# Splitting the shared transpose PSUM bank into an fp32 half and an fp16 half, with the tensor, scalar and vector steps reordered and their semaphore waits rewritten

A Trainium2 kernel in raw Bass, reviewed for correctness before it was run.

## The reference

~~~python
import numpy as np
import jax
import jax.numpy as jnp
def _softmax(x, axis=-1):
    return jax.nn.softmax(x, axis=axis)
def _gelu(x):
    return jax.nn.gelu(x, approximate=True)
def _silu(x):
    return jax.nn.silu(x)
def _sigmoid(x):
    return jax.nn.sigmoid(x)
def _layernorm(x, axis=-1, eps=1e-05):
    m = jnp.mean(x, axis=axis, keepdims=True)
    v = jnp.var(x, axis=axis, keepdims=True)
    return (x - m) / jnp.sqrt(v + eps)
def _scatter_add(tgt, idx, src, axis=0):
    return tgt.at[idx].add(src)
def _segment_sum(src, seg, n):
    return jax.ops.segment_sum(src, seg, n)
kernel_name = 'mk_prb_d1_jaxref_r4_421ae0'
def setup_inputs(seed: int=0):
    np.random.seed(seed)
    _w = jnp.asarray
    def _L0_attn_setup():
        import jax, jax.numpy as jnp
        import numpy as np
        D_MODEL = 256
        N_HEADS = 16
        HEAD_DIM = D_MODEL // N_HEADS
        BUCKET = 64
        key = jax.random.key(seed)
        k1, k2, k3 = jax.random.split(key, 3)
        B, T = (4, 1024)
        x = jax.random.normal(k1, (B, T, D_MODEL), dtype=jnp.float32)
        W_qkv = jax.random.normal(k2, (3 * D_MODEL, D_MODEL), dtype=jnp.float32) * D_MODEL ** (-0.5)
        W_out = jax.random.normal(k3, (D_MODEL, D_MODEL), dtype=jnp.float32) * D_MODEL ** (-0.5)
        return {'x': x, 'W_qkv': W_qkv, 'W_out': W_out}
    _L0_attn_in = _L0_attn_setup()
    def _L0_ffn_setup():
        import jax, jax.numpy as jnp
        import numpy as np
        BLOCK = 16
        _GRID = jnp.array([0.0, 0.5, 1.0, 1.5, 2.0, 3.0, 4.0, 6.0], dtype=jnp.float32)
        _MID = jnp.array([0.25, 0.75, 1.25, 1.75, 2.5, 3.5, 5.0], dtype=jnp.float32)
        def fp4_quant_dequant(x):
            shape = x.shape
            xb = x.reshape(shape[:-1] + (shape[-1] // BLOCK, BLOCK))
            scale = jnp.max(jnp.abs(xb), axis=-1, keepdims=True) / 6.0
            scale = jnp.maximum(scale, jnp.float32(1e-12))
            xn = xb / scale
            idx = jnp.searchsorted(_MID, jnp.abs(xn))
            q = _GRID[idx] * jnp.sign(xn) * scale
            return q.reshape(shape)
        def fp4_linear(x, w):
            xq = fp4_quant_dequant(x)
            wq = fp4_quant_dequant(w)
            return jnp.einsum('bsk,nk->bsn', xq, wq)
        key = jax.random.key(seed)
        k1, k2, k3, k4 = jax.random.split(key, 4)
        H, I = (256, 704)
        x = jax.random.normal(k1, (4, 1024, H), dtype=jnp.float32)
        w_gate = jax.random.normal(k2, (I, H), dtype=jnp.float32) * 0.02
        w_up = jax.random.normal(k3, (I, H), dtype=jnp.float32) * 0.02
        w_down = jax.random.normal(k4, (H, I), dtype=jnp.float32) * 0.02
        return {'x': x, 'w_gate': w_gate, 'w_up': w_up, 'w_down': w_down}
    _L0_ffn_in = _L0_ffn_setup()
    _d = {'L0_attn_x': _L0_attn_in['x'], 'L0_attn_W_qkv': _L0_attn_in['W_qkv'], 'L0_attn_W_out': _L0_attn_in['W_out'], 'L0_ffn_w_gate': _L0_ffn_in['w_gate'], 'L0_ffn_w_up': _L0_ffn_in['w_up'], 'L0_ffn_w_down': _L0_ffn_in['w_down']}
    _x0 = _d['L0_attn_x']
    _d['L0_attn_x'] = jax.random.normal(jax.random.fold_in(jax.random.key(seed), 1), (8, 2048, 256), dtype=_x0.dtype)
    del _x0
    return _d
def reference(L0_attn_x, L0_attn_W_qkv, L0_attn_W_out, L0_ffn_w_gate, L0_ffn_w_up, L0_ffn_w_down):
    def _L0_attn_ref(x, W_qkv, W_out):
        import jax, jax.numpy as jnp
        import numpy as np
        D_MODEL = 256
        N_HEADS = 16
        HEAD_DIM = D_MODEL // N_HEADS
        BUCKET = 64
        B, T, _ = x.shape
        qkv = x @ W_qkv.T
        qkv = qkv.reshape(B, T, 3 * N_HEADS, HEAD_DIM).transpose(0, 2, 1, 3)
        q, k, v = jnp.split(qkv, 3, axis=1)
        q = jax.nn.softmax(q, axis=-1) * HEAD_DIM ** (-0.5)
        k = jnp.exp(k)
        n = T // BUCKET
        bucket = lambda t: t.reshape(B, N_HEADS, n, BUCKET, HEAD_DIM)
        b_q, b_k, b_v = (bucket(q), bucket(k), bucket(v))
        b_k_sum = jnp.sum(b_k, axis=-2)
        b_k_cumsum = jnp.cumsum(b_k_sum, axis=-2)
        b_k_cumsum = jnp.pad(b_k_cumsum, ((0, 0), (0, 0), (1, 0), (0, 0)))[:, :, :-1]
        context = jnp.einsum('bhnsd,bhnse->bhnde', b_k, b_v)
        context = jnp.cumsum(context, axis=-3)
        context = jnp.pad(context, ((0, 0), (0, 0), (1, 0), (0, 0), (0, 0)))[:, :, :-1]
        den = jnp.einsum('bhnsd,bhnd->bhns', b_q, b_k_cumsum)
        D_inv = 1.0 / jnp.maximum(den, 1e-06)
        attn = jnp.einsum('bhnsd,bhnde,bhns->bhnse', b_q, context, D_inv)
        xo = attn.reshape(B, N_HEADS, T, HEAD_DIM)
        xo = xo.transpose(0, 2, 1, 3).reshape(B, T, D_MODEL)
        return xo @ W_out.T
    def _L0_ffn_ref(x, w_gate, w_up, w_down):
        import jax, jax.numpy as jnp
        import numpy as np
        BLOCK = 16
        _GRID = jnp.array([0.0, 0.5, 1.0, 1.5, 2.0, 3.0, 4.0, 6.0], dtype=jnp.float32)
        _MID = jnp.array([0.25, 0.75, 1.25, 1.75, 2.5, 3.5, 5.0], dtype=jnp.float32)
        def fp4_quant_dequant(x):
            shape = x.shape
            xb = x.reshape(shape[:-1] + (shape[-1] // BLOCK, BLOCK))
            scale = jnp.max(jnp.abs(xb), axis=-1, keepdims=True) / 6.0
            scale = jnp.maximum(scale, jnp.float32(1e-12))
            xn = xb / scale
            idx = jnp.searchsorted(_MID, jnp.abs(xn))
            q = _GRID[idx] * jnp.sign(xn) * scale
            return q.reshape(shape)
        def fp4_linear(x, w):
            xq = fp4_quant_dequant(x)
            wq = fp4_quant_dequant(w)
            return jnp.einsum('bsk,nk->bsn', xq, wq)
        gate = fp4_linear(x, w_gate)
        y = fp4_linear(x, w_up)
        h = jax.nn.silu(gate) * y
        return fp4_linear(h, w_down)
    x = L0_attn_x
    xn = _layernorm(x, axis=-1)
    x = x + _L0_attn_ref(xn, L0_attn_W_qkv, L0_attn_W_out) + _L0_ffn_ref(xn, L0_ffn_w_gate, L0_ffn_w_up, L0_ffn_w_down)
    return x
_drawn_inputs = setup_inputs
def setup_inputs(seed=0):
    import zlib
    import numpy as np
    out = dict(_drawn_inputs(seed))
    spreads = {}
    factors = {}
    for name, (base, spread) in spreads.items():
        noise = np.random.default_rng([zlib.crc32(name.encode()), seed]).standard_normal(out[name].shape)
        drawn = base * np.exp(spread * noise) if base else spread * noise
        out[name] = jnp.asarray(drawn.astype(out[name].dtype))
    for name, factor in factors.items():
        out[name] = (out[name] * factor).astype(out[name].dtype)
    return out
~~~

## The kernel before

This version passed the check below.

Parts that the change does not touch are left out, as marked.

~~~python
import concourse.bass as bass
from concourse import mybir
from contextlib import ExitStack
def linear_attention_fp4_ffn_block(nc, x, wqkv_t, wout_t, wgate, wup, wdown, out):
    fp32, fp16, bf16, i32, u16 = mybir.dt.float32, mybir.dt.float16, mybir.dt.bfloat16, mybir.dt.int32, mybir.dt.uint16
    ALU = mybir.AluOpType
    ACT = mybir.ActivationFunctionType
    AX = mybir.AxisListType
    ABSMAX = bass.bass_isa.ReduceOp.absmax
    P = 128
    NTOK, D = x.shape
    NT = NTOK // P
    NP = NT // 2
    HEADS, HD = 16, 16
    BUCKET = 64
    SEQ = 2048
    SEQ_TILES = SEQ // BUCKET
    KC = D // P
    HG = 2
    HH = HEADS // (2 * HG)
    VW = HH * HD
    CW = VW + HH
    SW = CW + HH
    F = wgate.shape[0]
    FH = F // 2
    BL = 16
    XB, FB = D // BL, F // BL
    HT = 2 * F // P
    FC = F // P
    FR = F - FC * P
    WR = 8
    WP = F // WR
    XS = 2.0 ** 11
    EPS = 1e-5
    SIX = 1.0 / 6.0
    TINY = 1e-12
    MSQ = float((0.185 * 2.0 ** 22) ** 0.5)
    MROUND = 563.0 * 8192.0 + 4096.0
    SIX_TIE = SIX * (1.0 + 2.5 * 2.0 ** -23)
    TIE = 1.0 - 2.0 ** -22
    UNTIE = 1.0 - 2.5 * 2.0 ** -23
    GRID16 = 1.5 * 2.0 ** 32
    XCH = 8
    STORE_LAG = 4
    MATRICES = (("gate", WP, WR * D), ("up", WP, WR * D), ("down", P, KC * F))
    ctx = ExitStack()
    with ctx:
        def sb(name, shape, dt=fp32):
            return ctx.enter_context(nc.sbuf_tensor(name, shape, dt))
        def pb(name):
            return ctx.enter_context(nc.psum_tensor(name, [P, 512], fp32))
        def sem(name):
            return ctx.enter_context(nc.semaphore(name))
# ... lines 54 to 57 left out
        raw_down = sb("raw_down", [P, KC, F])
        w_qkv = sb("w_qkv", [P, 2, KC, 3 * D], fp16)
        w_out = sb("w_out", [P, 2, KC, D], fp16)
        w_gate = sb("w_gate", [P, 2, KC, F], fp16)
        w_up = sb("w_up", [P, 2, KC, F], fp16)
        w_down_cat = sb("w_down_cat", [P, HT, D], fp16)
        w_down_lo = sb("w_down_lo", [P, FC + 1, D], fp16)
        mat_val = [w[:, :, :].rearrange("p c n -> p (c n)") for w in (raw_gate, raw_up, raw_down)]
        mat_mid = [sb(f"{name}_mid", [rows, width]) for name, rows, width in MATRICES]
        mat_mag = [sb(f"{name}_mag", [rows, width], bf16) for name, rows, width in MATRICES]
        q_rows = sb("q_rows", [P, 2, 2, WR * D], fp16)
        q_flat = q_rows[:, :, :, :].rearrange("p m s k -> p (m s k)")
        q_cols = sb("q_cols", [P, KC, 3 * F], fp16)
        wblk = sb("wblk", [P, 3, 4, WR * XB])
        amax = sb("amax", [P, 5])
# ... lines 73 to 81 left out
        ident32 = sb("ident32", [P, P])
        ident16 = sb("ident16", [P, P], fp16)
        minus16 = sb("minus16", [P, P], fp16)
        mask = sb("mask", [P, 2, CW])
        zeros16 = sb("zeros16", [P, 2 * HG * CW], fp16)
        neg_half = sb("neg_half", [P, 1])
        var_mul = sb("var_mul", [P, 1])
# ... lines 89 to 97 left out
        xn = sb("xn", [P, 2, D])
        xnt = sb("xnt", [P, 2, 2, D], fp16)
        qmax = sb("qmax", [P, 2, HEADS])
        qsh = sb("qsh", [P, 2, D])
# ... lines 102 to 104 left out
        vaug = sb("vaug", [P, 2, HG, 2, 2, CW])
        snap = sb("snap", [P, HG, 2, 2, SW])
        dz = sb("dz", [P, 2 * HG, 2 * HH])
        dmx = sb("dmx", [P, 2 * HG, HH])
        drec = sb("drec", [P, 2 * HG, HH])
        att = sb("att", [P, 2, D])
        att_t = sb("att_t", [P, 2, 2, D], fp16)
        xblk = sb("xblk", [P, 3, XB])
        xs_hi = sb("xs_hi", [P, 2 * XB], bf16)
        xs_lo = sb("xs_lo", [P, 2 * XB], fp16)
        xv = sb("xv", [P, D])
        xw = sb("xw", [P, D], u16)
        xu = sb("xu", [P, D], fp16)
        xq = sb("xq", [P, D], u16)
        xq_s = sb("xq_s", [P, 2, 2, D], fp16)
        xqt = sb("xqt", [P, 2, 2, D], fp16)
        th = sb("th", [P, 2, FH])
        ga = sb("ga", [P, 2, FH])
        h = sb("h", [P, 2, F])
        hblk = sb("hblk", [P, 3, FB])
        hrow = sb("hrow", [P, 3, 1])
        hs_hi = sb("hs_hi", [P, 2 * FB], bf16)
        hs_lo = sb("hs_lo", [P, 2 * FB], fp16)
        c_row = sb("c_row", [P, 2, 1])
        hv = sb("hv", [P, F])
        hw = sb("hw", [P, F], u16)
        hu = sb("hu", [P, F], fp16)
        hq = sb("hq", [P, F], u16)
        hq_s = q_flat[:, 0:4 * F].rearrange("p (t k) -> p t k", t=2)
        hqt = q_flat[:, 4 * F:4 * F + 2 * HT * P].rearrange("p (t m k) -> p t m k", t=2, k=P)
        osum = sb("osum", [P, 2, D])
        unit = [[pb("unit0a"), pb("unit0b")], [pb("unit1a"), pb("unit1b")]]
        ctxp = pb("ctxp")
        nump = pb("nump")
        outp = pb("outp")
        trp = pb("trp")
        prep_banks = [nump, outp, *unit[1]]
        tr32 = trp[:, 0:2 * P]
        tr16 = trp[:, 0:2 * P].bitcast(fp16)
        attp, downp = outp[:, 0:D], outp[:, D:2 * D]
        w_in = [sem(f"{name}_in") for name in ("gate", "up", "down", "qkv", "out")]
        x_in = sem("x_in")
        x_out = sem("x_out")
        pool_zero = sem("pool_zero")
        consts = sem("consts")
        minus_ready = sem("minus_ready")
        w_max = sem("w_max")
        factors = sem("factors")
        mat_step = [sem(f"{name}_step") for name, _, _ in MATRICES]
        mat_magic = [sem(f"{name}_magic") for name, _, _ in MATRICES]
        mat_hi = [sem(f"{name}_hi") for name, _, _ in MATRICES]
        mat_lo = [sem(f"{name}_lo") for name, _, _ in MATRICES]
        proj_hi = sem("proj_hi")
        proj_lo = sem("proj_lo")
        prep_tr = sem("prep_tr")
        prep_ev = sem("prep_ev")
        mean_done = sem("mean_done")
        squares_done = sem("squares_done")
        rstd_step = sem("rstd_step")
        xn_done = sem("xn_done")
        xnt_tr = sem("xnt_tr")
        xnt_split = sem("xnt_split")
        xnt_less = sem("xnt_less")
        qkv_done = sem("qkv_done")
        q_max = sem("q_max")
        q_shift = sem("q_shift")
        q_exp = sem("q_exp")
        kv_done = sem("kv_done")
        qt_tr = sem("qt_tr")
        qt_done = sem("qt_done")
        ctx_done = sem("ctx_done")
        snap_done = sem("snap_done")
        num_done = sem("num_done")
        att_step = sem("att_step")
        att_tr = sem("att_tr")
        att_split = sem("att_split")
        att_less = sem("att_less")
        xq_step = sem("xq_step")
        xq_round = sem("xq_round")
        xq_tr = sem("xq_tr")
        xqt_done = sem("xqt_done")
        gu_done = sem("gu_done")
        tanh_done = sem("tanh_done")
# ... lines 188 to 190 left out
        hq_tr = sem("hq_tr")
        hqt_done = sem("hqt_done")
        c_row_done = sem("c_row_done")
        proj_done = sem("proj_done")
# ... lines 195 to 214 left out
        def _(sp):
# ... lines 216 to 225 left out
            SP_N = SEQ_TILES // 2
# ... lines 227 to 260 left out
        def _(pool):
# ... lines 262 to 268 left out
            pool.wait_ge(pool_zero, 7)
            nc.gpsimd.affine_select(out=ident32[:, :], in_=ident32[:, :], compare_op=ALU.not_equal, fill=1.0,
                                    base=0, pattern=[[-1, P]], channel_multiplier=1).then_inc(pool_zero, 1)
            for i, (cols, pat) in enumerate(((mask[:, :, 0:VW].rearrange("p f (h e) -> p f h e", e=HD), [[-VW, 2], [-HD, HH], [0, HD]]),
                                             (mask[:, :, VW:CW], [[-VW, 2], [-HD, HH]]))):
                nc.gpsimd.affine_select(out=cols, in_=cols, compare_op=ALU.is_ge, fill=0.0, base=0,
                                        pattern=pat, channel_multiplier=1).then_inc(pool_zero, 1)
                pool.wait_ge(pool_zero, 9 + 2 * i)
                nc.gpsimd.affine_select(out=cols, in_=cols, compare_op=ALU.is_ge, fill=0.0, base=HD - 1,
                                        pattern=[[-step, n] for step, n in pat], channel_multiplier=-1).then_inc(pool_zero, 1)
            pool.wait_ge(pool_zero, 12)
# ... lines 280 to 308 left out
            def step(n, d):
                k, par, odd = 2 * n + d, d, 1 - d
                rstd_of(k + 4, par)
            step(-2, 0)
# ... lines 313 to 335 left out
        def _(act):
# ... lines 337 to 343 left out
            def copy_rows(m):
                for part in range(2):
                    for c in range(KC):
                        i = m * 4 + part * 2 + c
                        act.wait_ge(prep_tr, i + 1)
                        src = prep_banks[i % 4][:, :].bitcast(fp16)[:, 0:F]
                        nc.scalar.activation((w_gate, w_up)[m][:, part, c, :].rearrange("k (p r) -> k r p", r=WR),
                                             src.rearrange("k (r p) -> k r p", r=WR), ACT.Copy).then_inc(prep_ev, 1)
# ... lines 352 to 385 left out
            def normalise(n, d):
                if not is_tile(2 * n + d):
                    return
                nc.scalar.activation(xn[:, d % 2, :], xring[:, (n + d // 2) % XCH, d % 2, :], ACT.Identity,
                                     bias=shift[:, d % 2, :], scale=rstd[:, d % 2, :]).then_inc(xn_done, 1)
            def split_xnt(t, par, part):
                if not is_tile(t):
                    return
                act.wait_ge((xnt_tr, xnt_less)[part], after(t))
                if part == 0 and begun(t - 2):
                    act.wait_ge(qkv_done, after(t - 2))
                nc.scalar.activation(xnt[:, par, part, :], tr32, ACT.Copy).then_inc(xnt_split, 1)
            def exp_k(t, par):
                if not is_tile(t):
                    return
# ... lines 401 to 409 left out
            def exp_q(t, par):
# ... lines 411 to 415 left out
                nc.scalar.activation(qexp[:, par, :], qsh[:, par, :], ACT.Exp, scale=c_q[:, :]).then_inc(q_exp, 1)
            def copy_qt(t, par):
                if not is_tile(t):
                    return
                act.wait_ge(qt_tr, after(t))
                if begun(t - 2):
                    act.wait_ge(num_done, after(t - 2))
                nc.scalar.activation(qt[:, par, :], tr32, ACT.Copy).then_inc(qt_done, 1)
            def split_att(t, par, part):
                if not is_tile(t):
                    return
                act.wait_ge((att_tr, att_less)[part], after(t))
                if part == 0 and begun(t - 2):
                    act.wait_ge(proj_done, after(t - 2))
                nc.scalar.activation(att_t[:, par, part, :], tr32, ACT.Copy).then_inc(att_split, 1)
            def copy_xqt(t, par):
                if not is_tile(t):
                    return
                act.wait_ge(xq_tr, after(t))
                if begun(t - 2):
                    act.wait_ge(gu_done, after(t - 2, 2))
                nc.scalar.activation(xqt[:, par, :, :], tr16.rearrange("p (s k) -> p s k", s=2), ACT.Copy)\
                    .then_inc(xqt_done, 1)
            def tanh_gate(t, half, par):
                if not is_tile(t):
                    return
                act.wait_ge(gu_done, after(t, 2, half + 1))
                if begun(t - 1):
                    act.wait_ge(ga_done, after(t - 1, 2, half + 1))
                nc.scalar.activation(th[:, half, :], unit[(par + half) % 2][0][:, 0:FH], ACT.Tanh, scale=c_g[:, :])\
                    .then_inc(tanh_done, 1)
            def copy_hqt(t, par, fill):
                if not is_tile(t):
                    return
                m0, m1 = 4 * fill, min(4 * fill + 4, HT)
                act.wait_ge(hq_tr, after(t, 3, fill + 1))
                if begun(t - 2):
                    act.wait_ge(proj_done, after(t - 2))
                nc.scalar.activation(hqt[:, par, m0:m1, :], tr16[:, 0:(m1 - m0) * P]
                                     .rearrange("p (m k) -> p m k", k=P), ACT.Copy).then_inc(hqt_done, 1)
            def step(n, d):
                k, par, odd = 2 * n + d, d, 1 - d
                copy_hqt(k - 2, par, 0)
                split_att(k - 1, odd, 0)
                exp_k(k + 1, odd)
                split_att(k - 1, odd, 1)
                copy_hqt(k - 2, par, 1)
                copy_hqt(k - 2, par, 2)
                exp_q(k + 1, odd)
                tanh_gate(k, 0, par)
                split_xnt(k + 2, par, 0)
                normalise_waits(k + 3)
                mean_waits(n, d + 4)
                tanh_gate(k, 1, par)
                split_xnt(k + 2, par, 1)
                copy_qt(k + 1, odd)
                normalise(n, d + 3)
                mean_of(n, d + 4)
                squares_wait(k + 4)
                copy_xqt(k + 1, odd)
                squares_of(n, d + 4)
            magic_w(0)
            magic_w(1)
            step(-2, 0)
            step(-2, 1)
            for n, (w, dst) in enumerate(((raw_qkv, w_qkv), (raw_out, w_out))):
                act.wait_ge(factors, 8)
                nc.scalar.activation(dst[:, 0, :, :], w[:, :, :], ACT.Copy, scale=wscale[:, n:n + 1]).then_inc(proj_hi, 1)
                nc.scalar.activation(w[:, :, :], w[:, :, :], ACT.Copy, scale=wscale[:, n:n + 1]).then_inc(proj_hi, 1)
            step(-1, 0)
            high_rows(0)
            magic_w(2)
            copy_rows(0)
            high_rows(1)
            act.wait_ge(factors, 11)
            step(-1, 1)
            copy_rows(1)
            for i, (dst, parts) in enumerate(((w_down_cat[:, 0:4, :], P), (w_down_cat[:, 4:8, :], P),
                                              (w_down_cat[:, 8:11, :], P), (w_down_lo[:, 0:4, :], P),
                                              (w_down_lo[:, 4:5, :], P), (w_down_lo[0:FR, 5:6, :], FR))):
                act.wait_ge(prep_tr, 8 + i + 1)
                src = prep_banks[i % 4][:, :].bitcast(fp16)[0:parts, 0:dst.shape[1] * D]
                nc.scalar.activation(dst, src.rearrange("k (m n) -> k m n", n=D), ACT.Copy).then_inc(prep_ev, 1)
            for n in range(0, 2):
                for d in range(2):
                    step(n, d)
            with act.Fori(2, NP - 2) as n:
                for d in range(2):
                    step(n, d)
            for n in range(NP - 2, NP + 2):
                for d in range(2):
                    step(n, d)
        @block.vector
        def _(dve):
            def each(m, ap):
                return ap.rearrange("p (r j b) -> p r j b", j=BL, b=(XB, XB, FB)[m])
            def per_block(m, i):
                _, rows, width = MATRICES[m]
# ... lines 514 to 718 left out
            def scale_h(t, par, part):
# ... lines 720 to 723 left out
                if begun(t - 2):
                    dve.wait_ge(hq_tr, after(t - 2, 3))
                nc.vector.tensor_tensor(rows(hq_s[:, par, part * F:(part + 1) * F]), rows(hq[:, :].bitcast(fp16)),
                                        over_pairs((hs_hi, hs_lo)[part][:, :]), ALU.mult).then_inc(hq_step, 1)
            def scale_x(t, par):
                if not is_tile(t):
                    return
                rows = lambda ap: ap.rearrange("p (o c) -> p o c", c=2 * XB)
                dve.wait_ge(xq_round, after(t, 3))
                dve.wait_ge(xq_step, after(t, 8, 5))
                if begun(t - 2):
                    dve.wait_ge(xq_tr, after(t - 2))
                nc.vector.tensor_tensor(rows(xq_s[:, par, 0, :]), rows(xq[:, :].bitcast(fp16)), over_pairs(xs_hi[:, :]), ALU.mult)\
                    .then_inc(xq_step, 1)
                nc.vector.tensor_tensor(rows(xq_s[:, par, 1, :]), rows(xq[:, :].bitcast(fp16)), over_pairs(xs_lo[:, :]), ALU.mult)\
                    .then_inc(xq_step, 1)
            def row_factor(t, par):
                if not is_tile(t):
                    return
                dve.wait_ge(hq_step, after(t, 14, 7))
                nc.vector.scalar_tensor_tensor(hs_lo[:, :].rearrange("p (b i) -> p b i", i=2), twice(hblk[:, 1, :]), hrow[:, 2, :],
                                               hs_hi[:, :].rearrange("p (b i) -> p b i", i=2), ALU.mult,
                                               ALU.subtract).then_inc(hq_step, 1)
                if begun(t - 2):
                    dve.wait_ge(o_step, after(t - 2, 2))
                nc.vector.tensor_scalar(c_row[:, par, :], hrow[:, 1, :], c_d[:, :], None, ALU.mult)\
                    .then_inc(c_row_done, 1)
            def add_up(n, d, part):
                t = 2 * n + d
                if not is_tile(t):
                    return
                here = xring[:, (n + d // 2) % XCH, d % 2, :]
                if part == 0:
                    dve.wait_ge(proj_done, after(t))
                    if begun(t - 2):
                        dve.wait_ge(o_step, after(t - 2, 2))
                    nc.vector.scalar_tensor_tensor(osum[:, d % 2, :], attp, c_o[:, :], here, ALU.mult, ALU.add)\
                        .then_inc(o_step, 1)
                else:
                    dve.wait_ge(o_step, after(t, 2, 1))
                    dve.wait_ge(c_row_done, after(t))
                    nc.vector.scalar_tensor_tensor(here, downp, c_row[:, d % 2, :], osum[:, d % 2, :], ALU.mult,
                                                   ALU.add).then_inc(o_step, 1)
            def step(n, d):
                k, par, odd = 2 * n + d, d, 1 - d
                block_max_x(k + 2, par)
                scale_x(k + 1, odd)
                block_max_h(k - 1, odd)
                block_scales(k - 1, odd, k + 2, par)
                max_q(k + 1, odd)
                over_scales_h(k - 1, odd)
                shift_q(k + 1, odd)
                add_up(n, d - 3, 0)
                round_h(k - 1, 0)
                over_scales_x(k + 2, par)
                round_h(k - 1, 1)
                add_up(n, d - 3, 1)
                round_h(k - 1, 2)
                gate_h(k, 0, par)
                row_factor(k - 1, odd)
                round_x(k + 2, 0)
                times_up(k, 0, par)
                round_x(k + 2, 1)
                attention(k, par, 0)
                scale_h(k - 1, odd, 0)
                scale_h(k - 1, odd, 1)
                round_x(k + 2, 2)
                attention(k, par, 1)
                snapshot(k + 1)
                attention(k, par, 2)
                gate_h(k, 1, par)
                attention(k, par, 3)
                times_up(k, 1, par)
            nc.vector.memset(amax[:, :], 0.0).then_inc(w_max, 1)
            block_max_w(0)
            block_max_w(1)
            for i in range(3):
                scales_w(0, i)
                scales_w(1, i)
            over_scales_w(0)
            over_scales_w(1)
            dve.wait_ge(w_max, 1)
            dve.wait_ge(w_in[3], 16)
            nc.vector.tensor_reduce(amax[:, 0:1], raw_qkv[:, :, :].rearrange("p c n -> p (c n)"), AX.X, ALU.max,
                                    apply_absolute_value=True).then_inc(w_max, 1)
# ... lines 809 to 846 left out
            dve.wait_ge(mat_step[2], 9)
            down = [mat_mid[2][:, c * F:(c + 1) * F].rearrange("p (o i b) -> p o b i", i=2, b=FB) for c in range(KC)]
            cols = lambda c, i: q_cols[:, c, i * F:(i + 1) * F].rearrange("p (o b i) -> p o b i", i=2, b=FB)
            for i in range(2):
                for c in range(KC):
                    nc.vector.tensor_copy(cols(c, i), down[c]).then_inc(mat_hi[2], 1)
            dve.wait_ge(mat_hi[2], KC)
            for c in range(KC):
                nc.vector.tensor_tensor(cols(c, 2), down[c], cols(c, 0), ALU.subtract).then_inc(mat_lo[2], 1)
            dve.wait_ge(factors, 11)
            for n in range(0, 2):
                for d in range(2):
                    step(n, d)
            with dve.Fori(2, NP - 2) as n:
                for d in range(2):
                    step(n, d)
            for n in range(NP - 2, NP + 2):
                for d in range(2):
                    step(n, d)
        @block.tensor
        def _(pe):
            pe.wait_ge(consts, 7)
            pe.wait_ge(minus_ready, 1)
            def clear_context():
                nc.tensor.matmul(ctxp[:, 0:2 * HG * CW], zeros16[:, 0:P], zeros16[:, :], start=True, stop=True,
                                 skip_group_check=True).then_inc(ctx_done, 1)
            def three_passes(outs, stat_hi, stat_lo, hi, lo, first, last):
                for o, m in zip(outs, hi):
                    nc.tensor.matmul(o, stat_hi, m, start=first, stop=False)
                for o, m in zip(outs, lo):
                    nc.tensor.matmul(o, stat_hi, m, start=False, stop=False)
                for o, m in zip(outs, hi):
                    end = nc.tensor.matmul(o, stat_lo, m, start=False, stop=last)
                return end
            def transpose_xn(t, par):
                if not is_tile(t):
                    return
                pe.wait_ge(xn_done, after(t))
                if begun(t - 4):
                    pe.wait_ge(hqt_done, after(t - 4, 3))
                elif t > 0:
                    pe.wait_ge(xnt_split, after(t - 1, 2))
                    pe.wait_ge(xqt_done, after(t - 2))
                    pe.wait_ge(att_split, after(t - 3, 2))
                for c in range(KC):
                    last = nc.tensor.matmul(tr32[:, c * P:(c + 1) * P], xn[:, par, c * P:(c + 1) * P], ident32[:, :],
                                            start=(c == 0), stop=False, is_transpose=True, skip_group_check=True)
                last.then_inc(xnt_tr, 1)
            def less_xn(t, par):
                if not is_tile(t):
                    return
                pe.wait_ge(xnt_split, after(t, 2, 1))
                nc.tensor.matmul(tr32, minus16[:, :], xnt[:, par, 0, :], start=False, stop=True, skip_group_check=True)\
                    .then_inc(xnt_less, 1)
            def project_qkv(t, par):
                if not is_tile(t):
                    return
                pe.wait_ge(xnt_split, after(t, 2))
                if begun(t - 2):
                    pe.wait_ge(h_done, after(t - 2, 2, 1))
                outs = (unit[par][0][:, :], unit[par][1][:, 0:D])
                for c in range(KC):
                    hi, lo = ((w_qkv[:, s, c, D:3 * D], w_qkv[:, s, c, 0:D]) for s in range(2))
                    last = three_passes(outs, xnt[:, par, 0, c * P:(c + 1) * P], xnt[:, par, 1, c * P:(c + 1) * P],
                                        hi, lo, c == 0, c == KC - 1)
                last.then_inc(qkv_done, 1)
            def transpose_q(t, par):
                if not is_tile(t):
                    return
                pe.wait_ge(q_exp, after(t))
                pe.wait_ge(xnt_split, after(t + 1, 2))
                if begun(t - 3):
                    pe.wait_ge(hqt_done, after(t - 3, 3))
                for c in range(KC):
                    last = nc.tensor.transpose(tr32[:, c * P:(c + 1) * P], qexp[:, par, c * P:(c + 1) * P],
                                               ident32[:, :])
                last.then_inc(qt_tr, 1)
            def bucket(t, par, clears):
                if not is_tile(t):
                    return
                pe.wait_ge(snap_done, after(t))
                pe.wait_ge(qt_done, after(t))
                if begun(t - 1):
                    pe.wait_ge(att_step, after(t - 1, 4))
                for g in range(HG):
                    for s in range(2):
                        rows = slice(s * BUCKET, (s + 1) * BUCKET)
                        last = nc.tensor.matmul(nump[rows, g * 2 * SW:(g + 1) * 2 * SW],
                                                qt[:, par, g * P + s * BUCKET:g * P + (s + 1) * BUCKET],
                                                snap[:, g, s, :, :].rearrange("p f c -> p (f c)"), start=True, stop=True)
                last.then_inc(num_done, 1)
                if clears:
                    clear_context()
                    return
                pe.wait_ge(kv_done, after(t, 3))
                for g in range(HG):
                    for f in range(2):
                        last = nc.tensor.matmul(ctxp[f * VW:(f + 1) * VW, g * 2 * CW:(g + 1) * 2 * CW],
                                                kexp[:, par, g * P + f * VW:g * P + (f + 1) * VW],
                                                vaug[:, par, g, f, :, :].rearrange("p s c -> p (s c)"),
                                                start=False, stop=False, skip_group_check=True)
                last.then_inc(ctx_done, 1)
            def transpose_att(t, par):
                if not is_tile(t):
                    return
                pe.wait_ge(att_step, after(t, 4))
                if begun(t - 1):
                    pe.wait_ge(hqt_done, after(t - 1, 3, 1))
                pe.wait_ge(xqt_done, after(t + 1))
                for c in range(KC):
                    last = nc.tensor.matmul(tr32[:, c * P:(c + 1) * P], att[:, par, c * P:(c + 1) * P], ident32[:, :],
                                            start=(c == 0), stop=False, is_transpose=True, skip_group_check=True)
                last.then_inc(att_tr, 1)
            def less_att(t, par):
                if not is_tile(t):
                    return
                pe.wait_ge(att_split, after(t, 2, 1))
                nc.tensor.matmul(tr32, minus16[:, :], att_t[:, par, 0, :], start=False, stop=True, skip_group_check=True)\
                    .then_inc(att_less, 1)
            def transpose_xq(t, par):
                if not is_tile(t):
                    return
                pe.wait_ge(xq_step, after(t, 8))
                pe.wait_ge(qt_done, after(t))
                for i in range(2 * KC):
                    last = nc.tensor.transpose(tr16[:, i * P:(i + 1) * P],
                                               xq_s[:, par, i // KC, (i % KC) * P:(i % KC + 1) * P], ident16[:, :])
                last.then_inc(xq_tr, 1)
            def gate_up(t, half, par, chunks=range(KC)):
                if not is_tile(t):
                    return
                gate, up = unit[(par + half) % 2]
                pe.wait_ge(xqt_done, after(t))
                if half == 0:
                    if begun(t - 1) and 0 in chunks:
                        pe.wait_ge(h_done, after(t - 1, 2))
                elif 0 in chunks:
                    pe.wait_ge(q_shift, after(t + 1))
                    pe.wait_ge(kv_done, after(t + 1, 3))
                cols = slice(half * FH, (half + 1) * FH)
                for c in chunks:
                    hi, lo = ((w_gate[:, s, c, cols], w_up[:, s, c, cols]) for s in range(2))
                    last = three_passes((gate[:, 0:FH], up[:, 0:FH]), xqt[:, par, 0, c * P:(c + 1) * P],
                                        xqt[:, par, 1, c * P:(c + 1) * P], hi, lo, c == 0, c == KC - 1)
                if KC - 1 in chunks:
                    last.then_inc(gu_done, 1)
            def transpose_h(t, par, fill):
                if not is_tile(t):
                    return
                pe.wait_ge(hq_step, after(t, 14))
                if fill == 0:
                    pe.wait_ge(xqt_done, after(t + 2))
                    if begun(t - 1):
                        pe.wait_ge(hqt_done, after(t - 1, 3))
                else:
                    pe.wait_ge(hqt_done, after(t, 3, fill))
                if fill == 1:
                    pe.wait_ge(att_split, after(t + 1, 2))
                for i, m in enumerate(range(4 * fill, min(4 * fill + 4, HT))):
                    last = nc.tensor.transpose(tr16[:, i * P:(i + 1) * P], hq_s[:, par, m * P:(m + 1) * P],
                                               ident16[:, :])
                last.then_inc(hq_tr, 1)
            def project_att(t, par):
                if not is_tile(t):
                    return
                pe.wait_ge(att_split, after(t, 2))
                if begun(t - 1):
                    pe.wait_ge(o_step, after(t - 1, 2))
                for c in range(KC):
                    three_passes((attp,), att_t[:, par, 0, c * P:(c + 1) * P], att_t[:, par, 1, c * P:(c + 1) * P],
                                 (w_out[:, 0, c, :],), (w_out[:, 1, c, :],), c == 0, c == KC - 1)
            def project_h(t, par):
                if not is_tile(t):
                    return
                pe.wait_ge(hqt_done, after(t, 3))
                for m in range(HT):
                    nc.tensor.matmul(downp, hqt[:, par, m, :], w_down_cat[:, m, :], start=(m == 0), stop=False)
                    if m < FC:
                        nc.tensor.matmul(downp, hqt[:, par, m, :], w_down_lo[:, m, :], start=False, stop=False)
                nc.tensor.matmul(downp, hqt[0:FR, par, FC, :], w_down_lo[0:FR, FC, :], start=False, stop=True)\
                    .then_inc(proj_done, 1)
            def step(n, d, ends=False):
                k, par, odd = 2 * n + d, d, 1 - d
                transpose_h(k - 2, par, 0)
                project_qkv(k + 1, odd)
                transpose_att(k - 1, odd)
                bucket(k, par, ends)
                less_att(k - 1, odd)
                gate_up(k, 0, par, (0,))
                transpose_h(k - 2, par, 1)
                gate_up(k, 0, par, (1,))
                transpose_h(k - 2, par, 2)
                gate_up(k, 1, par, (0,))
                transpose_xn(k + 2, par)
                gate_up(k, 1, par, (1,))
                less_xn(k + 2, par)
                transpose_q(k + 1, odd)
                project_att(k - 2, par)
                transpose_xq(k + 1, odd)
                project_h(k - 2, par)
            clear_context()
            step(-2, 0)
            step(-2, 1)
            step(-1, 0)
            for n in range(2):
                if n == 1:
                    pe.wait_ge(proj_lo, 1)
                    step(-1, 1)
                for part in range(2):
                    pe.wait_ge((mat_hi, mat_lo)[part][n], 1)
                    for c in range(KC):
                        i = n * 4 + part * 2 + c
                        if i > 3:
                            pe.wait_ge(prep_ev, i - 3)
                        bank = prep_banks[i % 4][:, :].bitcast(fp16)
                        for r in range(WR):
                            last = nc.tensor.transpose(bank[:, r * WP:(r + 1) * WP],
                                                       q_rows[0:WP, n, part, r * D + c * P:r * D + (c + 1) * P],
                                                       ident16[0:WP, 0:WP])
                        last.then_inc(prep_tr, 1)
            pe.wait_ge(mat_hi[2], 2 * KC)
            lo0 = 2 * F
            for i, starts in enumerate(([m * P for m in range(0, 4)], [m * P for m in range(4, 8)],
                                        [m * P for m in range(8, 11)], [lo0 + m * P for m in range(0, 4)],
                                        [lo0 + 4 * P], [lo0 + 5 * P])):
                if i == 3:
                    pe.wait_ge(mat_lo[2], KC)
                pe.wait_ge(prep_ev, 8 + i - 3)
                bank = prep_banks[i % 4][:, :].bitcast(fp16)
                width = min(P, 3 * F - starts[0])
                for m, at in enumerate(starts):
                    for c in range(KC):
                        last = nc.tensor.transpose(bank[0:width, m * D + c * P:m * D + (c + 1) * P],
                                                   q_cols[:, c, at:at + width], ident16[:, :])
                last.then_inc(prep_tr, 1)
            pe.wait_ge(proj_lo, 2)
            pe.wait_ge(prep_ev, 14)
# ... lines 1084 to 1099 left out
def kernel(L0_attn_x, L0_attn_W_qkv, L0_attn_W_out, L0_ffn_w_gate, L0_ffn_w_up, L0_ffn_w_down):
# ... lines 1101 to 1103 left out
    B, T, D = L0_attn_x.shape
    BL = 16
# ... lines 1106 to 1120 left out
    args = [nc.dram_tensor(name, a.shape, mybir.dt.float32, kind="ExternalInput").ap() for name, a in arrays.items()]
    out = nc.dram_tensor("out", (B * T, D), mybir.dt.float32, kind="ExternalOutput").ap()
# ... lines 1123 to 1126 left out
~~~

## The change

The fp32 transposes (normalised x, q, attention output) and the fp16 transposes (quantised x and h) stop sharing the same columns of `trp`: `tr32` keeps the first half and `tr16` takes the second. A second transpose can then be in place before the scalar engine has copied the first one out, and quantised x can be transposed at the start of a step. The tensor, scalar and vector step orders are rearranged to use this. The waits are rewritten so that the tensor engine still never writes the bank while the scalar engine reads it.

~~~diff
--- before.py
+++ after.py
@@ -139,9 +139,9 @@
         outp = pb("outp")
         trp = pb("trp")
         prep_banks = [nump, outp, *unit[1]]
         tr32 = trp[:, 0:2 * P]
-        tr16 = trp[:, 0:2 * P].bitcast(fp16)
+        tr16 = trp[:, 2 * P:4 * P].bitcast(fp16)
         attp, downp = outp[:, 0:D], outp[:, D:2 * D]
         w_in = [sem(f"{name}_in") for name in ("gate", "up", "down", "qkv", "out")]
         x_in = sem("x_in")
         x_out = sem("x_out")
@@ -454,26 +454,26 @@
                 nc.scalar.activation(hqt[:, par, m0:m1, :], tr16[:, 0:(m1 - m0) * P]
                                      .rearrange("p (m k) -> p m k", k=P), ACT.Copy).then_inc(hqt_done, 1)
             def step(n, d):
                 k, par, odd = 2 * n + d, d, 1 - d
+                split_att(k - 1, odd, 0)
+                copy_xqt(k + 1, odd)
+                exp_k(k + 1, odd)
                 copy_hqt(k - 2, par, 0)
-                split_att(k - 1, odd, 0)
-                exp_k(k + 1, odd)
                 split_att(k - 1, odd, 1)
-                copy_hqt(k - 2, par, 1)
-                copy_hqt(k - 2, par, 2)
                 exp_q(k + 1, odd)
                 tanh_gate(k, 0, par)
                 split_xnt(k + 2, par, 0)
+                copy_hqt(k - 2, par, 1)
+                copy_hqt(k - 2, par, 2)
                 normalise_waits(k + 3)
                 mean_waits(n, d + 4)
+                split_xnt(k + 2, par, 1)
                 tanh_gate(k, 1, par)
-                split_xnt(k + 2, par, 1)
-                copy_qt(k + 1, odd)
                 normalise(n, d + 3)
                 mean_of(n, d + 4)
                 squares_wait(k + 4)
-                copy_xqt(k + 1, odd)
+                copy_qt(k + 1, odd)
                 squares_of(n, d + 4)
             magic_w(0)
             magic_w(1)
             step(-2, 0)
@@ -765,10 +765,10 @@
                     nc.vector.scalar_tensor_tensor(here, downp, c_row[:, d % 2, :], osum[:, d % 2, :], ALU.mult,
                                                    ALU.add).then_inc(o_step, 1)
             def step(n, d):
                 k, par, odd = 2 * n + d, d, 1 - d
+                scale_x(k + 1, odd)
                 block_max_x(k + 2, par)
-                scale_x(k + 1, odd)
                 block_max_h(k - 1, odd)
                 block_scales(k - 1, odd, k + 2, par)
                 max_q(k + 1, odd)
                 over_scales_h(k - 1, odd)
@@ -881,13 +881,10 @@
             def transpose_xn(t, par):
                 if not is_tile(t):
                     return
                 pe.wait_ge(xn_done, after(t))
-                if begun(t - 4):
-                    pe.wait_ge(hqt_done, after(t - 4, 3))
-                elif t > 0:
-                    pe.wait_ge(xnt_split, after(t - 1, 2))
-                    pe.wait_ge(xqt_done, after(t - 2))
+                if not begun(t - 4):
+                    pe.wait_ge(xqt_done, after(t - 1))
                     pe.wait_ge(att_split, after(t - 3, 2))
                 for c in range(KC):
                     last = nc.tensor.matmul(tr32[:, c * P:(c + 1) * P], xn[:, par, c * P:(c + 1) * P], ident32[:, :],
                                             start=(c == 0), stop=False, is_transpose=True, skip_group_check=True)
@@ -895,8 +892,10 @@
             def less_xn(t, par):
                 if not is_tile(t):
                     return
                 pe.wait_ge(xnt_split, after(t, 2, 1))
+                if begun(t - 4):
+                    pe.wait_ge(hqt_done, after(t - 4, 3, 2))
                 nc.tensor.matmul(tr32, minus16[:, :], xnt[:, par, 0, :], start=False, stop=True, skip_group_check=True)\
                     .then_inc(xnt_less, 1)
             def project_qkv(t, par):
                 if not is_tile(t):
@@ -949,26 +948,26 @@
             def transpose_att(t, par):
                 if not is_tile(t):
                     return
                 pe.wait_ge(att_step, after(t, 4))
-                if begun(t - 1):
-                    pe.wait_ge(hqt_done, after(t - 1, 3, 1))
-                pe.wait_ge(xqt_done, after(t + 1))
+                pe.wait_ge(qt_done, after(t + 1))
                 for c in range(KC):
                     last = nc.tensor.matmul(tr32[:, c * P:(c + 1) * P], att[:, par, c * P:(c + 1) * P], ident32[:, :],
                                             start=(c == 0), stop=False, is_transpose=True, skip_group_check=True)
                 last.then_inc(att_tr, 1)
             def less_att(t, par):
                 if not is_tile(t):
                     return
                 pe.wait_ge(att_split, after(t, 2, 1))
+                pe.wait_ge(xqt_done, after(t + 2))
                 nc.tensor.matmul(tr32, minus16[:, :], att_t[:, par, 0, :], start=False, stop=True, skip_group_check=True)\
                     .then_inc(att_less, 1)
             def transpose_xq(t, par):
                 if not is_tile(t):
                     return
                 pe.wait_ge(xq_step, after(t, 8))
-                pe.wait_ge(qt_done, after(t))
+                if begun(t - 1):
+                    pe.wait_ge(qt_done, after(t - 1))
                 for i in range(2 * KC):
                     last = nc.tensor.transpose(tr16[:, i * P:(i + 1) * P],
                                                xq_s[:, par, i // KC, (i % KC) * P:(i % KC + 1) * P], ident16[:, :])
                 last.then_inc(xq_tr, 1)
@@ -994,15 +993,16 @@
                 if not is_tile(t):
                     return
                 pe.wait_ge(hq_step, after(t, 14))
                 if fill == 0:
-                    pe.wait_ge(xqt_done, after(t + 2))
-                    if begun(t - 1):
-                        pe.wait_ge(hqt_done, after(t - 1, 3))
+                    pe.wait_ge(att_split, after(t + 1, 2, 1))
+                    pe.wait_ge(xqt_done, after(t + 3))
                 else:
                     pe.wait_ge(hqt_done, after(t, 3, fill))
                 if fill == 1:
                     pe.wait_ge(att_split, after(t + 1, 2))
+                if fill == 2:
+                    pe.wait_ge(xnt_split, after(t + 4, 2, 1))
                 for i, m in enumerate(range(4 * fill, min(4 * fill + 4, HT))):
                     last = nc.tensor.transpose(tr16[:, i * P:(i + 1) * P], hq_s[:, par, m * P:(m + 1) * P],
                                                ident16[:, :])
                 last.then_inc(hq_tr, 1)
@@ -1026,24 +1026,23 @@
                 nc.tensor.matmul(downp, hqt[0:FR, par, FC, :], w_down_lo[0:FR, FC, :], start=False, stop=True)\
                     .then_inc(proj_done, 1)
             def step(n, d, ends=False):
                 k, par, odd = 2 * n + d, d, 1 - d
-                transpose_h(k - 2, par, 0)
                 project_qkv(k + 1, odd)
+                transpose_xq(k + 1, odd)
                 transpose_att(k - 1, odd)
                 bucket(k, par, ends)
                 less_att(k - 1, odd)
-                gate_up(k, 0, par, (0,))
+                transpose_h(k - 2, par, 0)
+                gate_up(k, 0, par)
                 transpose_h(k - 2, par, 1)
-                gate_up(k, 0, par, (1,))
+                transpose_xn(k + 2, par)
+                gate_up(k, 1, par, (0,))
+                less_xn(k + 2, par)
                 transpose_h(k - 2, par, 2)
-                gate_up(k, 1, par, (0,))
-                transpose_xn(k + 2, par)
                 gate_up(k, 1, par, (1,))
-                less_xn(k + 2, par)
                 transpose_q(k + 1, odd)
                 project_att(k - 2, par)
-                transpose_xq(k + 1, odd)
                 project_h(k - 2, par)
             clear_context()
             step(-2, 0)
             step(-2, 1)
~~~

## The check

The check is the build for the chip, then a run in the instruction-level simulator with its race detector on. The run must end, and the outputs must be finite and agree with the reference within bounds. The ways it can end:

A. it passes
B. a data race: two accesses to the same memory (SBUF, PSUM or DRAM) that nothing orders, a PSUM bank conflict among them
C. a semaphore race: a wait that different increments can meet, or an increment or clear that is not ordered with a wait and can change what the wait sees
D. deadlock or hang: instructions wait on each other for ever, whether the build finds the cycle, the simulator stops, or the run times out
E. NaN or inf turns up in an output or on the way
F. wrong values: finite, but they differ from the reference by more than the check allows
G. a read of memory that was never written or still holds another tile's data, or an access out of bounds
H. the build refuses the kernel: no space, an operand or instruction that the hardware rules do not allow, or a check of the builder such as low-precision accumulation
I. the chip stops the program with an error

## The review, before the run

**Bank `trp`.** Both halves lie in one 2 KiB bank, so disjoint columns protect nothing. By the Trainium skill's PSUM page, a PE write and a ScalarE read of one bank and quadrant collide at any columns. Every PE write must therefore be ordered against every ACT read.

- PE writes in step k: xq(k+1), att(k-1), less_att, h0(k-2), h1, xn(k+2), less_xn, h2, q(k+1).
- ACT reads: att part 0, xqt, h0, att part 1, xn part 0, h1, h2, xn part 1, qt.

Steady state, write by write:
- xq(k+1): `qt_done, after(t - 1)` covers the last read of the step before.
- att: waits for `qt_done` of tile k. ACT reads att part 0 first, after `att_tr`, so the xqt read also falls after this write.
- less_att and h0: both are held by `att_split` part 0 and by `xqt_done` of k+1 (`after(t + 2)`, `after(t + 3)`).
- h1: `hqt_done` of fill 0 and both `att_split`s of k-1.
- xn: no bank wait. Every earlier read is closed by h1's waits, and the next ACT read is `split_xnt(k + 2, par, 0)`, after `xnt_tr`. The h1 copy comes after that read. Safe.
- less_xn: `xnt_split` part 0 and `hqt_done, after(t - 4, 3, 2)`.
- h2: the same two reads.
- q: `xnt_split, after(t + 1, 2)` and all three `hqt_done`s.

**Written bits.** A start, or any 2-byte transpose, clears the whole bank's bits on the quadrants it writes (same page). An fp16 transpose between an fp32 transpose and its `minus16` matmul would turn the subtraction into an overwrite. Only `bucket` stands between transpose_att and less_att, and only `gate_up(k, 1, par, (0,))` between transpose_xn and less_xn. Both use other banks. Clearing bits keeps the data, so att part 1 may be read after h0 is written.

**Prologue.**
- xq(0) has no `qt_done` wait, but `project_qkv(0)` just before it waits for both xnt splits.
- xn(1), xn(2) and xn(3) wait for `xqt_done` 1, 2 and 3. xn(3) also needs `att_split` 2, which covers att(0).
- From xn(4) on, h(k-2) exists and its waits take over.
- xn(0) now takes waits with zero or negative targets. The old code already did so at t = 1.

**Epilogue.**
- In step NT, att(NT-1) follows the h2 copy of NT-3 through `project_h`, which waits for `hqt_done` 3.
- `after(t + 1, 2, 1)`, `after(t + 3)` and `after(t + 4, 2, 1)` run past the last tile. The old code waited on `after(t + 2)` and `after(t + 1, 2)` at t = NT-1, so `after` must clamp. Its three-argument form past the end is new in the visible code, and the definition is not shown.

**xq_step.** transpose_xq no longer sits behind transpose_q, whose `q_exp` wait covered scale_x indirectly. If block_max_x increments `xq_step`, the old DVE order would let target 8(t+1) be met before the lo write. Running `scale_x(k + 1, odd)` first makes its second increment exactly 8(t+1). If block_max_x does not increment it, the order does not matter.

**Deadlock.** PE and ACT chain forward:
- xq and att release att part 0 and xqt.
- less_att and h0 follow, then the h0 copy and att part 1.
- h1 and xn follow, then xn part 0 and the h1 copy.
- less_xn and h2 follow, then the h2 copy and xn part 1, then q.

copy_xqt needs only the first DVE operation of step k. tanh half 0 needs `gate_up(k, 0, par)`, which waits for nothing later. No cycle was found.

**Buffer reuse.** xqt is guarded by `gu_done` of t-2, xq_s by `xq_tr`, hqt and att_t by `proj_done`, qt by `num_done`, and xnt by `qkv_done`. `project_qkv` moved first but keeps its `h_done` wait for the `unit` banks.

**Shapes.** 256 fp32 columns give 512 fp16. xq fills all of them; fill 2 writes and reads 384.

**Least trust:** `after(..., i)` past the last tile in transpose_h, followed by the exact `xq_step` count.

A 81%, B 6%, C 2%, D 6%, E 1%, F 2%, G 1%, H 1%, I 0%.

Forecast: A

## The result

The version passed the check. It also gave the right result on a Trainium2 chip.

## An earlier try

An earlier version of this change failed with a data race:

~~~text
PsumBankConflict: PSUM bank conflict (core 0): Activation READ(trp) and the earlier PE WRITE(trp) both use PSUM bank 7, partitions 0-31, and nothing orders them: the earlier instruction is PE instruction #263 and engine Activation is only synchronized with PE instructions through #259. Two engines may not access one 2048-byte PSUM bank within the same 32-partition quadrant at the same time, reads included and whether or not their bytes overlap (here partitions 0-127 on PE and 0-127 on Activation): the bank is one single-ported RAM per partition and the hardware does not arbitrate. On trn2 the NEFF runs to completion and NRT reports TRAINIUM_NC_ERROR_TYPE_PSUM_COLLISION (NRT_EXEC_COMPLETED_WITH_ERR, code 1004), a colliding read can return corrupted data and a colliding Activation or DVE write is mostly dropped; measured for every pairing of a PE write, an Activation read or write and a DVE read or write in one block, clean across quadrants and across banks. Order the two with a semaphore wait, or put them on different banks. (neuron-cc's scheduler fences such pairs, in a pass concourse does not run; Tile serializes the accesses to each PSUM bank.)
[cut]
~~~

From that version to this one:

~~~diff
--- before.py
+++ after.py
@@ -452,28 +452,28 @@
                 if begun(t - 2):
                     act.wait_ge(proj_done, after(t - 2))
                 nc.scalar.activation(hqt[:, par, m0:m1, :], tr16[:, 0:(m1 - m0) * P]
                                      .rearrange("p (m k) -> p m k", k=P), ACT.Copy).then_inc(hqt_done, 1)
             def step(n, d):
                 k, par, odd = 2 * n + d, d, 1 - d
                 split_att(k - 1, odd, 0)
                 copy_xqt(k + 1, odd)
                 exp_k(k + 1, odd)
+                copy_hqt(k - 2, par, 0)
                 split_att(k - 1, odd, 1)
-                copy_hqt(k - 2, par, 0)
                 exp_q(k + 1, odd)
                 tanh_gate(k, 0, par)
                 split_xnt(k + 2, par, 0)
                 copy_hqt(k - 2, par, 1)
-                split_xnt(k + 2, par, 1)
+                copy_hqt(k - 2, par, 2)
                 normalise_waits(k + 3)
                 mean_waits(n, d + 4)
-                copy_hqt(k - 2, par, 2)
+                split_xnt(k + 2, par, 1)
                 tanh_gate(k, 1, par)
                 normalise(n, d + 3)
                 mean_of(n, d + 4)
                 squares_wait(k + 4)
                 copy_qt(k + 1, odd)
                 squares_of(n, d + 4)
             magic_w(0)
             magic_w(1)
             step(-2, 0)
~~~

## Which parts matter

Each of these was run through the same check:

- the change without its part at lines 769 to 899 (from `block_max_x(k + 2, par)`) of the kernel before: failed with a data race ("RaceCondition: Single-core race (core 0) / READ(xq_s) without proper synchronization with prior op WRITE(xq_s) which is DVE instruction #52, but this READ is only synchronized with DVE instructions through #51. / Prior Instruction I-1344 : DVE TensorTensor out=[dt.float16@xq_s_set+256:[[1024, 128], [1, 256]]] in=[dt.float16@xq_set:[[256, 128], [1, 256]], dt.float16@xs_lo_set:[[32, 128], [0, 8], [1, 32]]] op=AluOpType.mult  update:S[xq_step]++1")
- the change without its part at lines 953 to 964 (from `if begun(t - 1):`) of the kernel before: failed with a data race ("PsumBankConflict: PSUM bank conflict (core 0): PE WRITE(trp) and the earlier Activation READ(trp) both use PSUM bank 7, partitions 0-31, and nothing orders them: the earlier instruction is Activation instruction #59 and engine PE is only synchronized with Activation instructions through #58. Two engines may not access one 2048-byte PSUM bank within the same 32-partition quadrant at the same time, reads included and whether or not their bytes overlap (here partitions 0-127 on Activation and 0-127 on PE): the bank is one single-ported RAM per partition and")
- the change without its part at lines 970 to 1000 (from `pe.wait_ge(qt_done, after(t))`) of the kernel before: deadlocked ("DeadlockException: Deadlock detected! / simulate(): machine quiescent with 21 timeline(s) still parked — deadlock: /   core 0 I-1391: parked on SemWait { wait: SyncWait { sync_type: semaphore, id: 131, ant_name: Some("xn_done"), wait_mode: sem_ge_imm, wait_value: Some(3), wait_reg: None }, receive_overhead_ns: 7 }")

## Why

All the transposes into `trp` share one bank, so the order has to hold both ways. No PE write may start before the ACT reads ahead of it have ended, and no ACT read may start while any PE write to the bank is in flight. The version does this by alternating groups in each step:

- PE writes xq and att; ACT reads att part 0 and xqt.
- PE writes less_att and h0; ACT reads h0 and att part 1.
- PE writes h1 and xn; ACT reads xn part 0 and h1.
- PE writes less_xn and h2; ACT reads h2 and xn part 1.
- PE writes q; ACT reads qt.

Each ACT group starts with the read that waits for the last write of the PE group before it.

**ACT order.** The earlier try had `split_att(k - 1, odd, 1)` ahead of `copy_hqt(k - 2, par, 0)`, and `split_xnt(k + 2, par, 1)` ahead of the copy of fill 2. A part-1 read then waited only for `att_less` or `xnt_less`, while PE could already be writing the next h fill. The tool reported an Activation read synchronised through PE #259 against a PE write #263. A gap of four fits the four transposes of fill 0 after less_att, if waits take no number; fill 2 has only three (HT = 11). The present order makes ACT wait for the whole fill first. The data of part 1 survives because `tr16 = trp[:, 2 * P:4 * P]` uses other columns and a cleared bit leaves data alone.

**less_att.** `pe.wait_ge(xqt_done, after(t + 2))` holds it until the xqt copy is done. The run with the old waits of transpose_att and less_att raced: PE was synchronised through Activation #58 and the read was #59. This fits less_att, since `att_split` part 0 and `copy_xqt` are neighbours on ACT. The `qt_done` wait of transpose_att is already covered by the one in transpose_xq just before it, where that tile exists.

**xq_step.** In PE's new order, transpose_xq no longer follows the transpose_q of its own tile, so only `xq_step, after(t, 8)` protects `xq_s`. With block_max_x first, the run raced on the lo product: the read was synchronised one DVE instruction short, at #51 of #52. That fits an increment from block_max_x bringing the count to 8(t+1) at the hi product. With `scale_x(k + 1, odd)` first, the lo product is then the eighth increment of its tile. That run also restored the old xn waits, but the memory named is `xq_s`.

**transpose_xq.** In PE's step, `transpose_xq(k + 1, odd)` now stands before `transpose_q(k + 1, odd)`. The old `qt_done, after(t)` would make the earlier one wait for a copy that only the later one can release. The run that kept it deadlocked. Counted out: at k = -1, transpose_xq(0) parks, so ACT parks in copy_xqt(0) and never reaches normalise(2), the third `xn_done`. The value 3 in the message agrees; its engine is not named. `after(t - 1)` looks back to the q of the previous step.

**Not settled.** The part-out runs grouped several edits, and each reports only its first failure. The waits of less_xn and of fills 0 and 2, the two part-1 reorderings and the column split were none of them run singly. Without the split, att would overwrite xq before copy_xqt reads it; not run. That `after` clamps past the last tile is inferred from the passes of the old and the new version; its definition is not shown.

## On a chip

The version also gave the right result on a Trainium2 chip at these shapes. In general, the Trainium skill's PSUM page says that the hardware neither stalls nor arbitrates bank collisions, and that a colliding read can come back wrong near the edge of the overlap even without an error, so a right chip run without an ordering argument proves less than the detector's clean pass.

## The review in hindsight

The forecast was right. What decided it was treating both halves of `trp` as one bank and going through every PE write with its wait. The `xq_step` paragraph was also right: it said that, if block_max_x increments `xq_step`, the old DVE order would let the target "be met before the lo write", and the run with that order put back failed on exactly that write. It left open whether block_max_x increments; the run fits that it does.

There is one real flaw. "Steady state, write by write" mostly checks one direction, a PE write after earlier ACT reads. For h0 and h2 it names the waits that hold the write, and never asks what keeps the following part-1 read from overlapping it. That direction is where the earlier try failed. The answer was in the ACT step: `copy_hqt(k - 2, par, 0)` stands before `split_att(k - 1, odd, 1)`, and the copy of fill 2 before `split_xnt(k + 2, par, 1)`. The review recites this order under "Deadlock" but does not name it as what prevents a bank conflict. A version with those lines swapped would have passed the same write-by-write argument.

The place given least trust, `after` past the last tile, caused no failure.

## What to carry to other kernels

When two engines share a PSUM bank, check each write against the reads before it and each read against the writes that may already follow the one it waits for; within one quadrant, reads by two engines collide as well, and disjoint columns do not help. When a step's instructions are reordered, look for waits that were only covered by a neighbour: recount the semaphore target over every instruction that increments it. A wait that only a later instruction of the same engine can lead to being met deadlocks, so work out which earlier access the moved instruction must still follow, and wait for that one.
